# A change to a kernel

A Trainium2 kernel in raw Bass. Each change is traced through the code before it is run; then its result is given, and at the end why.

## The inputs

The reference program's inputs, by name, type and shape:

~~~text
x: float32 [625, 1024]
src: int32 [20625]
dst: int32 [20625]
edge_type_8: int32 [20625]
L0_gnn_weight: float32 [8, 1024, 1024]
L0_gnn_root: float32 [1024, 1024]
L0_gnn_bias: float32 [1024]
L0_gnn_w_gate: float32 [2048, 1024]
L0_gnn_b_gate: float32 [1024]
L0_ffn_weight_int8: int8 [1024, 1024]
L0_ffn_weight_scale: float32 [1024, 1]
L0_ffn_bias: float32 [1024]
L1_gnn_W: float32 [1024, 1024]
L1_gnn_b: float32 [1024]
L1_ffn_router_w: float32 [1024, 8]
L1_ffn_w1: float32 [8, 1024, 256]
L1_ffn_b1: float32 [8, 256]
L1_ffn_w2: float32 [8, 256, 1024]
L1_ffn_b2: float32 [8, 1024]
L1_ffn_sw1: float32 [1024, 256]
L1_ffn_sb1: float32 [256]
L1_ffn_sw2: float32 [256, 1024]
L1_ffn_sb2: float32 [1024]
~~~

## The kernel

This version passes the check below. Parts that the changes do not touch are left out, as marked.

~~~python
from contextlib import ExitStack
import numpy as np
import concourse.bass as bass
from concourse import mybir
F32 = mybir.dt.float32
F32R = mybir.dt.float32r
BF16 = mybir.dt.bfloat16
I32 = mybir.dt.int32
I8 = mybir.dt.int8
ALU = mybir.AluOpType
ACT = mybir.ActivationFunctionType
AX = mybir.AxisListType.X
N, D, R, E = 625, 1024, 8, 20625
P, C = 125, 5
NPAD = 626
HV = ((0, 314), (314, 312))
HX = D + 2
TH = HX // 3
RI = R * N
TILES = 164
TG = 4
HR = 112
NG = TILES // TG
# ... lines 24 to 27 left out
HC = CAP // 2
# ... lines 29 to 33 left out
RT = 10
SW = 2048
NHE = 8
NB = 8
WINDOWS = (0, 2, 4, 6)
SOLE = 10
ROWS = [[(slice(0, 128), c * P, 128)] for c in range(C - 1)] + [[(slice(0, 112), 500, 112), (slice(112, P), 612, 13)]]
HALF = (slice(0, 512), slice(512, D))
# ... lines 42 to 47 stand in the diff
    def up(self, *events):
        self.n += self.step
        for ev in events:
            self.value_of[ev] = (self.sem, self.n)
        return self.sem, self.step
class Waiter:
    def __init__(self, e):
        self.e, self.had = e, {}
    def wait_ge(self, sem, value):
        if self.had.get(id(sem), 0) < value:
            self.had[id(sem)] = value
            self.e.wait_ge(sem, value)
# ... lines 60 to 68 left out
class Banks:
    def __init__(self):
# ... lines 71 to 81 stand in the diff
        return b, old
    def drop(self, *names):
        for name in names:
            del self.held[name]
def gnn_ffn_kernel(nc, x, src, dst, typ, w_root, w_rel, w_gate, w_gnn, w_e1, w_e2, w_s1, w_s2, w_int8,
# ... lines 87 to 94 left out
    with ExitStack() as ctx:
        def sb(name, shape, dt, where=ctx):
            return where.enter_context(nc.sbuf_tensor(name, shape, dt))
        phx = ExitStack()
# ... lines 99 to 125 left out
        xTh = sb("xTh", [128, 8, NPAD], F32R)
        xTl = sb("xTl", [128, 8, NPAD], F32R)
# ... lines 128 to 140 stand in the diff
        identb = sb("identb", [128, 128], BF16)
# ... lines 142 to 155 left out
        rw = sb("rw", [128, 8, 8], F32)
# ... lines 157 to 162 stand in the diff
        Atot128 = sb("Atot", [128, C, N], F32, ph1)
        sb("hole1", [128, NHE * 514 - C * N], F32, ph1)
# ... lines 165 to 167 left out
        sb("hole2", [P, 9851 - NHE * 514 - C * N - 1024 - N], F32, ph1)
        Ar128 = sb("Ar", [128, 2, C, N], F32R, ph1)
# ... lines 170 to 175 stand in the diff
        kc = sb("kc", [128, TILES], F32, ph0)
        KR = sb("KR", [128, 4, TG * 128], F32, ph0)
        EQ = sb("EQ", [128, TG, TG * 128], BF16, ph0)
        later = sb("later", [128, (2 * TG - 1) * 128], BF16, ph0)
        cnt = sb("cnt", [128, TILES], F32, ph0)
        kd1 = sb("kd1", [128, TILES], F32, ph0)
# ... lines 182 to 187 stand in the diff
        uTl = sb("uTl", [128, 8, NPAD], F32R, ph3)
        sb("hole3", [P, 2 * C * D - 16 * NPAD], F32, ph3)
        X128 = sb("X", [128, C, D], F32, ph3)
        ph3.close()
        U, AT, BA, BB, Atot, Ar, X = (t[0:P] for t in (U128, AT128, BA128, BB128, Atot128, Ar128, X128))
# ... lines 193 to 215 left out
        def count(name, step=1):
            counts.append(Count(ctx.enter_context(nc.semaphore(name)), value_of, step))
            return counts[-1]
        def at(*event):
            return value_of[event] if known else value_of.get(event, (None, 0))
        product = count("products_done")
        a_hi, v_lo = count("act_high_parts"), count("dve_low_parts")
        a_row, v_row, p_row = count("act_done"), count("dve_done"), count("pool_done")
# ... lines 224 to 230 stand in the diff
        d_zero, d_slot = [count(f"adj_zeroed{i}", 16) for i in range(2)], count("slots_zeroed", 16)
# ... lines 232 to 235 left out
        d_he = [count(f"h_out{i}", 16) for i in range(NHE)]
# ... lines 237 to 242 left out
        d_sc = count("slots_filled", 16)
        d_xe = [count(f"slots_in{i}", 16) for i in range(4)]
        d_eo = [count(f"expert_out{i}", 16) for i in range(3)]
# ... lines 246 to 261 stand in the diff
        for hf in range(2):
# ... lines 263 to 269 left out
        for n in range(8):
# ... lines 271 to 273 left out
            if n == 6:
                group(w_e1[7], 128, *[("e1", 7, t) for t in range(4)])
# ... lines 276 to 295 stand in the diff
                e.copy(h, s).then_inc(*a_hi.up(*[("hi", t) for t in step(i)]))
                i = step(i)[-1] + 1
            split[0] = i
        def low_parts(e, on, to, split):
            i = split[0]
            while i < len(tiles) and step(i)[-1] < to:
                s, h, l = places(i)
                on.wait_ge(*at("hi", i))
                e.tensor_tensor(l, s, h.bitcast(F32), ALU.subtract).then_inc(*v_lo.up(*[("lo", t) for t in step(i)]))
                i = step(i)[-1] + 1
            split[0] = i
# ... lines 307 to 310 left out
        for a in range(0, NS * D // 128, 1534):
# ... lines 312 to 317 stand in the diff
        hs_stat = lambda k, c: (hsh[:, k, c * P:(c + 1) * P], hsl[:, k, c * P:(c + 1) * P])
# ... lines 319 to 328 left out
        own_tile = lambda j, hf: len(tiles) + 2 * j + hf
# ... lines 330 to 352 stand in the diff
            rows_in(U128, 0, d_x[0], ("x", 0))
# ... lines 354 to 359 left out
            on.wait_ge(*at("loaded", 0))
            rows_in(U128, 3, d_x[3], ("x", 3))
# ... lines 362 to 374 stand in the diff
                    on.wait_ge(*at("keys out"))
                    for kg in range(4):
                        e.dma_start(KR[:, kg, :], keyflat[kg * TG * 128:(kg + 1) * TG * 128].partition_broadcast(128)).then_inc(
# ... lines 378 to 428 left out
        def tensor(e, on):
            def turn(name, c, source, *ready):
                for q in range(2):
# ... lines 432 to 435 left out
                    for j in range(4):
                        k = 4 * q + j
# ... lines 438 to 453 stand in the diff
                        for ev in (*ready, *(old if k == 0 else ())):
                            on.wait_ge(*at(*ev))
                        ins = three(b, first + k, stat(k, c), k == 0, k == K - 1)
                        if k == K - 1:
                            ins.then_inc(*product.up((*name, c), *([("used", first + k)] if c == C - 1 else [])))
                        elif c == C - 1:
                            ins.then_inc(*product.up(("used", first + k)))
                banks.drop(*[(*name, c) for c in range(C)])
            def by_chunk(name, first, K, stat, freed, ready, between, middle):
                took = [banks.take((*name, c), freed(c)) for c in range(C)]
                for c, (b, old) in enumerate(took):
                    for k in range(K):
                        on.wait_ge(*at("lo", first + k))
                        for ev in (*ready(c), *(old if k == 0 else ())):
                            on.wait_ge(*at(*ev))
                        ins = three(b, first + k, stat(k, c), k == 0, k == K - 1)
                        if k == K - 1:
                            ins.then_inc(*product.up((*name, c), *([("used", first + k)] if c == C - 1 else [])))
                        elif c == C - 1:
                            ins.then_inc(*product.up(("used", first + k)))
                        if k == K // 2:
                            middle(c)
                    between(c)
            def end_chunks(name):
                banks.drop(*[(*name, c) for c in range(C)])
# ... lines 479 to 481 left out
            def keys_turned(c):
                if c == 1:
                    b, freed = banks.take(("keys",), ("key columns",))
                    for g in range(2):
                        on.wait_ge(*at("key rows"))
                        for ev in freed:
                            on.wait_ge(*at(*ev))
# ... lines 489 to 502 stand in the diff
# ... lines 503 to 529 left out
            took = [banks.take(("many", i)) for i in range(7)]
# ... lines 531 to 534 left out
            def gate_part(hf, k, c, b, old):
# ... lines 536 to 542 left out
                done = ([("gate", hf, c)] if k == 15 else []) + ([("used", i)] if c == C - 1 else [])
# ... lines 544 to 676 left out
                expert_in(n, (0,), tile["e1", n, 0], xeh[:, n % 2], xel[:, n % 2], (("xel", n, 1, 1),), lambda f, v: ("hm", n, f, v), True)
# ... lines 678 to 682 left out
                        i = tile["e2", n, hf, k]
# ... lines 684 to 827 left out
        def rest_products(e, on, freed):
# ... lines 829 to 839 left out
                    ins.then_inc(*g_pe.up(("g products", hf, k)))
# ... lines 841 to 847 stand in the diff
                e.activation(sm[:, 0, c:c + 1], mv[:, c, 1:2], ACT.Sqrt, bias=epst[:, 0:1]).then_inc(*a_row.up((name, "root", c)))
# ... lines 849 to 861 left out
            def pads(name, *ready):
                for t in (uTh, uTl):
                    for ev in ready:
                        on.wait_ge(*at(*ev))
                    e.activation(t[:, :, N:NPAD], onesf[:, 0:8].unsqueeze(2), ACT.Copy, scale=0.0).then_inc(*a_row.up((name,)))
            def key_rows(g):
                on.wait_ge(*at("equal", g - 4))
                e.dma_start(KR[:, g % 4, :], keyflat[g * TG * 128:(g + 1) * TG * 128].partition_broadcast(128)).then_inc(*d_kr[g % 4].up(("kr", g)))
            def adjacency_copy(r):
# ... lines 871 to 876 stand in the diff
                e.copy(ar_flat(r % 2), acb[r % 2]).then_inc(*a_row.up(("adj", r)))
            on.wait_ge(*at("eps"))
            e.activation(sm[:, 7, 0:1], epst[:], ACT.Sqrt).then_inc(*a_row.up(("table",)))
# ... lines 880 to 890 left out
            for c in range(2, C):
# ... lines 892 to 926 stand in the diff
                if q == 0 and 0 < r < R - 1:
                    adjacency_copy(r + 1)
            for ic in range(C):
                on.wait_ge(*at("adj turned", ic))
                e.copy(AT[:, ic, 0:4 * P], ps[0:P, banks.of["adj turn", ic, 0], 0:4 * P]).then_inc(*a_out.up(("at", ic, 0)))
# ... lines 932 to 957 left out
                on.wait_ge(*at("used", tile["gate", 1, 7]))
# ... lines 959 to 1021 left out
                    highs(tile["e1", n, t] + RT)
# ... lines 1023 to 1025 left out
                    highs(tile["e2", n, t // 2, t % 2] + RT)
# ... lines 1027 to 1072 left out
            for c in range(1, C):
                g = gathered[2 * c + 1]
                on.wait_ge(*at("back", 2 * c + 1))
                on.wait_ge(*at("comb"))
# ... lines 1077 to 1083 stand in the diff
                e.bn_stats(st[:, c, hf, :], source[:, c, HALF[hf]]).then_inc(*v_row.up((name, "stat", c, hf)))
            def begin(name, c):
                on.wait_ge(*at(name, "stat", c, 0))
                on.wait_ge(*at(name, "stat", c, 1))
# ... lines 1088 to 1118 left out
            def key_window(g):
                cols = slice(g * TG, (g + 1) * TG)
# ... lines 1121 to 1172 left out
            on.wait_ge(*at("n1", "f", C - 1))
            e.tensor_tensor(norm1[:, 0, :].unsqueeze(2), mv[:, :, 0:1], sm[:, 3, :].unsqueeze(2), ALU.mult).then_inc(*v_row.up(("first shift",)))
            e.tensor_scalar(norm1[:, 1, :], sm[:, 3, :], -1.0, None, ALU.mult).then_inc(*v_row.up())
            e.tensor_scalar(norm1[:, 2, :], sm[:, 3, :], 1.0, None, ALU.add).then_inc(*v_row.up())
# ... lines 1177 to 1200 stand in the diff
                if q == 0:
                    e.tensor_scalar(cn[:, r, c:c + 1], ps[0:P, b, 0:1], 1.0, None, ALU.max).then_inc(*v_out.up(("numbers", r, c)))
# ... lines 1203 to 1333 left out
                on.wait_ge(*at("used", tile["gate", 1, 7]))
# ... lines 1335 to 1418 left out
                    e.scalar_tensor_tensor(out=X[:, c, HALF[hf]], in0=ps[0:P, banks.of["sum", c, hf], :], scalar=deg[:, 3, c:c + 1], in1=X[:, c, HALF[hf]],
                                           op0=ALU.mult, op1=ALU.add).then_inc(*v_out.up(("x3", c, hf)))
# ... lines 1421 to 1493 left out
            e.tensor_reduce(sif[0:P], sv[:].rearrange("p k c n -> p (k c) n"), AX, ALU.add).then_inc(*v_row.up(("slot",)))
# ... lines 1495 to 1552 left out
                    lows(tile["e1", n, t] + RT)
# ... lines 1554 to 1556 left out
                    lows(tile["e2", n, t // 2, t % 2] + RT)
# ... lines 1558 to 1668 left out
        def pool(e, on):
# ... lines 1670 to 1701 left out
            for g in range(NG):
                to = adder(g)
# ... lines 1704 to 1714 left out
            def total(r):
                arf = ar_flat(r % 2).bitcast(F32)
                on.wait_ge(*at("adj", r))
                if r == 0:
                    on.wait_ge(*at("slot zero"))
                    for hf in range(2):
                        for c in range(C):
                            on.wait_ge(*at("h_out", R - 1, hf, c))
# ... lines 1723 to 1725 left out
                    e.tensor_tensor(flat, flat, arf, ALU.add).then_inc(*p_row.up(("total", r)))
# ... lines 1727 to 1732 stand in the diff
            for r in range(R):
# ... lines 1734 to 1757 left out
            e.iota(BA[:, 0:CAP], pattern=[[1, CAP]], base=NS7, channel_multiplier=0, **loose).then_inc(*p_row.up(("slot numbers",)))
            for c in range(C):
                for k in range(2):
                    on.wait_ge(*at("SI"))
                    on.wait_ge(*at("n4", "norm", c))
                    on.wait_ge(*at("slot zero"))
                    e.indirect_dma_start(xed, bass.IndirectOffsetOnAxis(ap=SI[:, k, c:c + 1], axis=0), U128[:, c, :], None).then_inc(*d_sc.up(("filled",)))
            def slots_in(n):
                for j in range(2):
                    q, row = xe_row(n, j)
# ... lines 1768 to 1784 left out
        def many_pool(e, on):
            for ev in many_starts:
                on.wait_ge(*at(*ev))
            for r in range(R):
# ... lines 1789 to 1794 left out
                before = None
                for hf in range(2):
                    for way in (5, 6):
                        for k in range(C):
# ... lines 1799 to 1803 left out
                            before = ("f spread", r, hf, way, k)
# ... lines 1805 to 1856 left out
    def up(w):
        return w.reshape(-1, 8, 128, 256).transpose(0, 2, 1, 3).reshape(-1, 128, 2048)
# ... lines 1859 to 1887 left out
~~~

## The check

Each version is built for the chip and then run in the instruction-level simulator with its race detector on. The run must end, and the outputs must be finite and agree with the reference within bounds. A version can fail by a data race, a semaphore race, a deadlock, NaN or inf, wrong values, a read of memory that it has not written, or a refusal by the build. The simulator fills memory that was never written with NaN and refuses most reads of bytes that still belong to an earlier tile. The race detector takes semaphore waits and drains, with what follows from them, as order. Queue order serves between TensorE's matmuls and transposes, except in the row-tile case below; on another engine it does not order a compute instruction's write after an earlier compute instruction's read, whatever the distance. It also counts as data races, when nothing orders them, two engines on one PSUM bank and 32-partition quadrant, reads included; two matmuls from different row tiles of one tiling mode into one bank and quadrant; and two Pool instructions in which different Q7 cores both read or both write the same 16 partitions, the cores being counted from each operand's start partition. A wait on an engine's compute instruction covers its earlier compute instructions. Most reads of SBUF or PSUM bytes last written under another tensor's name are refused, padding included.

## Change 1, to the kernel above

~~~diff
--- before.py
+++ after.py
@@ -42,6 +42,12 @@
 LV = ((0, 250), (250, 124), (374, 252))
 LATE = [(R - 2, 0), (R - 1, 0), (R - 2, 1), (R - 2, 2), (R - 1, 1), (R - 1, 2)]
 ORDER = [(r, q) for r in range(R - 2) for q in range(3)] + LATE
+UNITS = [*range(1, R + 1), 0]
+FAST = (6, 7, 8)
+KINDS = ("b11", "t2", "t3", "t1", "t4", "b21", "b22")
+FL = 4 * len(KINDS)
+KEYS_IN_FAST = (3, 10, 17, 24)
+S_AT = 3
 class Count:
     def __init__(self, sem, value_of, step=1):
         self.sem, self.value_of, self.step, self.n = sem, value_of, step, 0
@@ -71,11 +77,14 @@
         self.clear()
     def clear(self):
         self.turn, self.held, self.freed, self.of = 0, {}, [()] * NB, {}
-    def take(self, name, *freed):
-        while self.turn % NB in self.held.values():
-            self.turn += 1
-        b = self.turn % NB
-        self.turn += 1
+    def take(self, name, *freed, where=None):
+        if where is None:
+            while self.turn % NB in self.held.values():
+                self.turn += 1
+            where = self.turn % NB
+        assert where not in self.held.values()
+        b = where
+        self.turn = where + 1
         self.held[name] = self.of[name] = b
         old = self.freed[b]
         self.freed[b] = freed or old
@@ -128,13 +137,20 @@
         norm1 = sb("norm1", [P, 4, C], F32)
         rc = sb("rc", [P, R, C], F32)
         sb("holex", [128, 2 * C * D - 16 * NPAD - (4 + R) * C], F32)
+        Sx = sb("Sx", [128, 10, 4, P], F32R, phx)
+        phx.close()
         U128 = sb("U", [128, C, D], F32)
         stage = sb("stage", [128, 2, SW], F32)
         rh = sb("rh", [128, RT, 512], F32R)
         rl = sb("rl", [128, RT, 512], F32R)
         EOs = sb("EOs", [HC, 3, D], F32, phx)
         phx.close()
+        stageC = sb("stageC", [128, SW], F32, phx)
+        V2 = sb("V2", [128, 2, 512], F32, phx)
+        phx.close()
         AT128 = sb("AT", [128, C, N], F32R)
+        stageE = sb("stageE", [128, SW], F32, phx)
+        phx.close()
         BA128 = sb("BA", [128, D], F32)
         BB128 = sb("BB", [128, D], F32)
         ident = sb("ident", [128, 128], F32)
@@ -157,6 +173,8 @@
         rwh = sb("rwh", [128, 8, 8], F32R)
         rwl = sb("rwl", [128, 8, 8], F32R)
         b1s = sb("b1s", [128, 9, 2], F32)
+        V3 = sb("V3", [128, 2, 512], F32, phx)
+        phx.close()
         W8a = sb("W8a", [128, 4, D // 4], I32)
         ps = ctx.enter_context(nc.psum_tensor("ps", [128, NB, 512], F32))
         ph1 = ExitStack()
@@ -170,6 +188,8 @@
         ph1.close()
         ph0 = ExitStack()
         He = sb("He", [128, NHE, 514], F32, ph0)
+        V5 = sb("V5", [128, 512], F32, phx)
+        phx.close()
         er = [sb(f"er{i}", [128, 2, 128], I32, ph0) for i in range(3)]
         kr0 = sb("kr0", [HR, 2, 128], F32, ph0)
         kr1 = sb("kr1", [HR, 2, 128], F32, ph0)
@@ -182,6 +202,8 @@
         idx = sb("idx", [128, TILES], I32, ph0)
         dum = sb("dum", [128, TG], F32, ph0)
         Z = sb("Z", [128, 1534], F32, ph0)
+        Sy = sb("Sy", [128, 6, 4, P], F32R, ph0)
+        stageD = sb("stageD", [128, SW], F32, ph0)
         ph0.close()
         ph3 = ExitStack()
         uTh = sb("uTh", [128, 8, NPAD], F32R, ph3)
@@ -224,7 +246,7 @@
         a_out, v_out = count("act_evicted"), count("dve_evicted")
         f_pe, f_dve = count("many_products"), count("many_dve")
         g_pe, g_dve = count("rest_products"), count("rest_dve")
-        d_group = [count(f"weights{i}", 16) for i in range(2)]
+        d_group = [count(f"weights{i}", 16) for i in range(5)]
         d_x = [count(f"x_in{c}", 16) for c in range(C)]
         d_edge, d_key = count("edges_in", 16), count("keys_out", 16)
         d_ba, d_bb = count("row_a_in", 16), count("row_b_in", 16)
@@ -246,16 +268,44 @@
         d_g = [count(f"expert_back{i}", 16) for i in range(2 * C)]
         d_out = count("out_stored", 16)
         banks = Banks()
-        groups, tiles, tile = [], [], {}
-        def group(source, rows, *names, width=512):
+        groups, tiles, tile, vacant, latest = [], [], {}, [], {}
+        place = [stage[:, 0, :], stage[:, 1, :], stageC[:], stageD[:], stageE[:]]
+        stage_turn = [0]
+        def group(source, rows, *names, width=512, where=None):
+            if where is None:
+                where = stage_turn[0] % 2
+                stage_turn[0] += 1
+            g, mine = len(groups), []
             for t, name in enumerate(names):
                 tile[name] = len(tiles)
-                tiles.append((len(groups), t, rows, width))
-            groups.append((source, width, len(names)))
-        for q in range(4):
-            group(w_root[q], 128, *[("root", q // 2, q % 2 * 4 + t) for t in range(4)])
-        for q in range(4 * R):
-            group(w_rel[q], 128, *[("rel", q // 4, q % 4 // 2, q % 2 * 4 + t) for t in range(4)])
+                mine.append(len(tiles))
+                tiles.append((("loaded", g), where, t, rows, width))
+            groups.append((source, width, len(names), where, names[0] if names else None))
+            vacant.append([(part, i) for i in latest.get(where, []) for part in ("hi", "lo")])
+            latest[where] = mine
+            return g
+        def fast_group(u):
+            r, of = u - 1, {}
+            for kind, q, where in (("b11", 0, 0), ("b12", 2, 1), ("b22", 3, 2), ("b21", 1, 4)):
+                of[kind] = group(w_rel[4 * r + q], 128, where=where)
+                groups[of[kind]] = (w_rel[4 * r + q], 512, 4, where, ("fast", u, kind))
+            for kind in KINDS:
+                where = {"b11": 0, "t1": 0, "t3": 1, "b22": 2, "t2": 3, "t4": 3, "b21": 4}[kind]
+                latest[where] = []
+                for j in range(4):
+                    tile["fast", u, kind, j] = len(tiles)
+                    latest[where].append(len(tiles))
+                    came = ("loaded", of[kind]) if kind in of else ("made", u, kind, j // 2)
+                    tiles.append((came, where, j, 128, 512))
+            return of
+        fast_loads = {}
+        for u in UNITS:
+            if u in FAST:
+                fast_loads[u] = fast_group(u)
+            else:
+                for q in range(4):
+                    kind = ("root",) if u == 0 else ("rel", u - 1)
+                    group(w_root[q] if u == 0 else w_rel[4 * (u - 1) + q], 128, *[(*kind, q // 2, q % 2 * 4 + t) for t in range(4)])
         h_of = lambda r: hd[r].rearrange("p (c w) -> p c w", c=C)
         for r, q in ORDER:
             group(h_of(r)[:, :, q * TH:(q + 1) * TH], P, *[("h", r, q, k) for k in range(C)], width=TH)
@@ -276,20 +326,28 @@
         unit_tile = lambda unit, hf, k: tile[("root", hf, k) if unit == 0 else ("rel", unit - 1, hf, k)]
         Z0, G0, S1, H0 = tile["gate", 0, 0], tile["gnn", 0, 0], tile["s1", 0], tile["h", 0, 0, 0]
         in_h = range(H0, H0 + 3 * C * R)
-        slot = lambda i: (i + 1) % RT
+        slot = lambda i: (i - H0) % RT
+        F0 = {u: tile["fast", u, "b11", 0] for u in FAST}
+        out_order = []
+        for u in UNITS:
+            if u in FAST:
+                out_order += [(u, 1, 1), (u, 3, 1), (u, 1, 0), (u, 3, 0), (u, 0, 0), (u, 2, 0), (u, 4, 0), (u, 0, 1), (u, 2, 1), (u, 4, 1)]
+            elif u:
+                out_order += [(u, c, hf) for hf in range(2) for c in range(C)]
+        out_no = {name: s for s, name in enumerate(out_order)}
         def places(i):
-            g, t, rows, width = tiles[i]
+            _, where, t, rows, width = tiles[i]
             if i in in_h:
-                s, ring = stage[0:rows, g % 2, 0:C * TH].rearrange("p (k n) -> p k n", k=C), slice(slot(i), slot(i) + C)
+                s, ring = place[where][0:rows, 0:C * TH].rearrange("p (k n) -> p k n", k=C), slice(slot(i), slot(i) + C)
                 return s, rh[0:rows, ring, 0:TH], rl[0:rows, ring, 0:TH]
-            return stage[0:rows, g % 2, t * 512:(t + 1) * 512], rh[0:rows, slot(i), :], rl[0:rows, slot(i), :]
+            return place[where][0:rows, t * 512:(t + 1) * 512], rh[0:rows, slot(i), :], rl[0:rows, slot(i), :]
         def step(i):
             return range(i, i + C) if i in in_h else range(i, i + 1)
         def high_parts(e, on, to, split):
             i = split[0]
             while i < len(tiles) and step(i)[-1] < to:
                 s, h, _ = places(i)
-                on.wait_ge(*at("loaded", tiles[i][0]))
+                on.wait_ge(*at(*tiles[i][0]))
                 for t in step(i):
                     if t >= RT:
                         on.wait_ge(*at("used", t - RT))
@@ -312,6 +370,13 @@
             n = min(1534, NS * D // 128 - a)
             zeros.append((xev[:, a:a + n], Z[:, 0:n]))
         zeros.append((eod[NS7:NS7 + 128, :], Z[:, 0:D]))
+        def s_piece(n, p):
+            high = Sx[:, 2 * n + p, :, :]
+            low = Sx[:, 8 + p, :, :] if n == 0 else Sy[:, 2 * (n - 1) + p, :, :]
+            return high, low
+        s_raw = [V3[:, 0, 0:4 * P], V3[:, 1, 0:4 * P], V2[:, 0, 0:4 * P], V2[:, 1, 0:4 * P]]
+        s_raw = [t.rearrange("p (k n) -> p k n", k=4) for t in s_raw]
+        s_stat = lambda n, p, j: tuple(t[:, j, :] for t in s_piece(n, p))
         x_stat = lambda k, c: (xTh[:, k, c * P:(c + 1) * P], xTl[:, k, c * P:(c + 1) * P])
         u_stat = lambda k, c: (uTh[:, k, c * P:(c + 1) * P], uTl[:, k, c * P:(c + 1) * P])
         z_stat = lambda k, c: x_stat(k, c) if k < 8 else u_stat(k - 8, c)
@@ -330,23 +395,22 @@
         h_out = [("h_out", R - 1, hf, c) for hf in range(2) for c in range(C)]
         def sync(e, on):
             def load(g):
-                source, width, n = groups[g]
-                name = next(k for k, i in tile.items() if tiles[i][0] == g)
-                if g >= 2:
-                    for i in range(len(tiles)):
-                        if tiles[i][0] == g - 2:
-                            on.wait_ge(*at("hi", i))
-                            on.wait_ge(*at("lo", i))
+                source, width, n, where, name = groups[g]
+                for ev in vacant[g]:
+                    on.wait_ge(*at(*ev))
+                if name[0] == "fast" and name[2] == "b12" and name[1] != FAST[0]:
+                    for h in range(2):
+                        on.wait_ge(*at("made", name[1] - 1, "t3", h))
                 if name[0] == "h":
                     for c in range(C):
                         on.wait_ge(*at("h_out", name[1], min(name[2], 1), c))
-                if g in (tiles[tile["e1", 2, 0]][0], tiles[tile["e2", 0, 0, 0]][0]):
+                if name in (("e1", 2, 0), ("e2", 0, 0, 0)):
                     on.wait_ge(*at("slots_in", 0, 1))
-                to = stage[:, g % 2, 0:n * width]
+                to = place[where][:, 0:n * width]
                 if name[0] == "h":
                     to = to.rearrange("p (k n) -> p k n", k=n)
-                e.dma_start(to, source).then_inc(*d_group[g % 2].up(("loaded", g)))
-            first = lambda *name: tiles[tile[name]][0]
+                e.dma_start(to, source).then_inc(*d_group[where].up(("loaded", g)))
+            first = lambda *name: tiles[tile[name]][0][1]
             def rows_in(to, c, sem, *events):
                 for place, row, n in ROWS[c]:
                     e.dma_start(to[place, c, :], x[row:row + n, :]).then_inc(*sem.up(*events))
@@ -362,13 +426,18 @@
             on.wait_ge(*at("loaded", 1))
             on.wait_ge(*at("last rows zero"))
             rows_in(U128, 4, d_x[4], ("x", 4))
-            on.wait_ge(*at("x", 3))
-            e.dma_start(BA128[:], rbias.partition_broadcast(128)).then_inc(*d_ba.up(("rbias",)))
             def adjacency_in(r):
                 on.wait_ge(*at("adj", r - 2))
                 e.dma_start(acr[r % 2], adjacency(r, 0)).then_inc(*d_adj[r % 2].up(("acb first", r)))
             for g in range(2, first("h", 0, 0, 0)):
                 load(g)
+                if g == first("root", 0, 4):
+                    for j in range(4):
+                        for part in ("hi", "lo"):
+                            on.wait_ge(*at(part, tile["fast", FAST[-1], "b21", j]))
+                    for h in range(2):
+                        on.wait_ge(*at("made", FAST[-1], "t4", h))
+                    e.dma_start(BA128[:], rbias.partition_broadcast(128)).then_inc(*d_ba.up(("rbias",)))
                 if g == 3:
                     on.wait_ge(*at("key rows"))
                     e.dma_start(keyd.rearrange("(g p) q -> p g q", g=2), kr1[:]).then_inc(*d_key.up(("keys out",)))
@@ -438,16 +507,16 @@
                         ins = e.transpose(ps[:, b, j * P:(j + 1) * P], source[:, c, k * 128:(k + 1) * 128], ident[0:P, 0:P])
                     ins.then_inc(*product.up((name, "turned", c, q)))
                     banks.drop((name, "turn", c, q))
-            def three(b, i, stats, first, last):
-                rows, width = tiles[i][2:]
+            def three(b, i, stats, first, last, again=False):
+                rows, width = tiles[i][3:]
                 mh, ml = rh[0:rows, slot(i), 0:width], rl[0:rows, slot(i), 0:width]
                 sh, sl = stats
                 parts = [(sh, mh), (sh, ml)] + ([(sl, mh)] if sl is not None else [])
                 for n, (a, m) in enumerate(parts):
-                    ins = e.matmul(ps[0:P, b, 0:width], a, m, start=first and n == 0, stop=last and n == len(parts) - 1)
+                    ins = e.matmul(ps[0:P, b, 0:width], a, m, start=first and n == 0, stop=last and n == len(parts) - 1, skip_group_check=again)
                 return ins
-            def by_tile(name, first, K, stat, freed, ready=()):
-                took = [banks.take((*name, c), freed(c)) for c in range(C)]
+            def by_tile(name, first, K, stat, freed, ready=(), where=None):
+                took = [banks.take((*name, c), freed(c), where=where[c] if where else None) for c in range(C)]
                 for k in range(K):
                     for c, (b, old) in enumerate(took):
                         on.wait_ge(*at("lo", first + k))
@@ -489,14 +558,76 @@
                         rows = (HR, TILES - HR)[g]
                         e.transpose(ps[:, b, g * HR:g * HR + rows], kr1[0:rows, g, :], ident[0:rows, 0:rows]).then_inc(*product.up(("keys turned",)))
                     banks.drop(("keys",))
-            for unit in range(R + 1):
+            def fast_unit(u, of):
+                t0 = F0[u]
+                last = lambda kind: tile["fast", u, kind, 3]
+                def part(kind, j, role, stat, start, stop, *ready):
+                    i = tile["fast", u, kind, j]
+                    b, old = held[role]
+                    on.wait_ge(*at("lo", i))
+                    for ev in (*ready, *(old if start else ())):
+                        on.wait_ge(*at(*ev))
+                    return three(b, i, stat, start, stop, kind in ("t4", "b21", "b22"))
+                def ends(ins, kind, j, role, last_role):
+                    done = ([("fast", u, kind, role)] if j == 3 else []) + ([("used", tile["fast", u, kind, j])] if role == last_role else [])
+                    if done:
+                        ins.then_inc(*product.up(*done))
+                held = {}
+                for p in range(2):
+                    held["W", p] = banks.take(("fast", u, "W", p), ("he", u, 2 * p, 0), where=of.get(("W", p)))
+                held["E", 1] = banks.take(("fast", u, "E", 1), ("he", u, 4, 0), where=of.get(("E", 1)))
+                for p in range(2):
+                    held["X", p] = banks.take(("fast", u, "X", p), ("v2", u, p), where=of.get(("X", p)))
+                for p in range(2):
+                    held["Y", p] = banks.take(("fast", u, "Y", p), ("he", u, 2 * p + 1, 0), where=of.get(("Y", p)))
+                for j in range(4):
+                    for p in range(2):
+                        ends(part("b11", j, ("W", p), x_stat(j, 2 * p), j == 0, j == 3), "b11", j, ("W", p), ("E", 1))
+                    ends(part("b11", j, ("E", 1), x_stat(j, 4), j == 0, j == 3), "b11", j, ("E", 1), ("E", 1))
+                for j in range(4):
+                    for p in range(2):
+                        ends(part("t2", j, ("X", p), s_stat(1, p, j), j == 0, j == 3, ("s lo", 1, p)), "t2", j, ("X", p), ("X", 1))
+                banks.drop(("fast", u, "X", 0), ("fast", u, "X", 1))
+                for j in range(4):
+                    for p in range(2):
+                        ends(part("t3", j, ("Y", p), s_stat(2, p, j), j == 0, j == 3, ("s lo", 2, p)), "t3", j, ("Y", p), ("Y", 1))
+                held["Z", 0] = banks.take(("fast", u, "Z", 0), ("he", u, 0, 1), where=of.get(("Z", 0)))
+                held["Z", 1] = banks.take(("fast", u, "Z", 1), ("he", u, 2, 1), where=held["X", 0][0])
+                held["E", 2] = banks.take(("fast", u, "E", 2), ("he", u, 4, 1), where=held["X", 1][0])
+                for j in range(4):
+                    for p in range(2):
+                        ends(part("t1", j, ("Z", p), s_stat(0, p, j), j == 0, j == 3, ("s lo", 0, p)), "t1", j, ("Z", p), ("E", 2))
+                    ends(part("t1", j, ("E", 2), x_stat(j, 4), j == 0, j == 3), "t1", j, ("E", 2), ("E", 2))
+                for j in range(4):
+                    for p in range(2):
+                        ends(part("t4", j, ("Y", p), x_stat(4 + j, 2 * p + 1), False, j == 3, ("v3", u, p)), "t4", j, ("Y", p), ("Y", 1))
+                for j in range(4):
+                    for p in range(2):
+                        ends(part("b21", j, ("W", p), x_stat(4 + j, 2 * p), False, j == 3, ("v1", u, p)), "b21", j, ("W", p), ("E", 1))
+                    ends(part("b21", j, ("E", 1), x_stat(4 + j, 4), False, j == 3, ("v5", u)), "b21", j, ("E", 1), ("E", 1))
+                for j in range(4):
+                    for p in range(2):
+                        ends(part("b22", j, ("Z", p), s_stat(3, p, j), False, j == 3, ("s lo", 3, p), ("he", u, 2 * p + 1, 1)), "b22", j, ("Z", p), ("E", 2))
+                    ends(part("b22", j, ("E", 2), x_stat(4 + j, 4), False, j == 3), "b22", j, ("E", 2), ("E", 2))
+                banks.drop(*[("fast", u, *role) for role in held if role[0] != "X"])
+                return {role: b for role, (b, _) in held.items()}
+            had = {}
+            for n, unit in enumerate(UNITS):
+                if unit in FAST:
+                    of = {} if not had else {("W", 0): had["Y", 0], ("W", 1): had["Y", 1], ("E", 1): had["W", 0], ("X", 0): had["W", 1], ("X", 1): had["E", 1],
+                                             ("Y", 0): had["Z", 0], ("Y", 1): had["Z", 1], ("Z", 0): had["E", 2]}
+                    had = fast_unit(unit, of)
+                    continue
                 for hf in range(2):
-                    freed = lambda c, unit=unit, hf=hf: ("u" if unit == 0 else "he", unit, c, hf) if unit else ("u", 0, c, hf)
+                    freed = lambda c, unit=unit, hf=hf: ("he", unit, c, hf) if unit else ("u", 0, c, hf)
                     first = unit_tile(unit, hf, 0)
-                    if unit == 0 and hf == 0:
-                        by_chunk(("unit", 0, 0), first, 8, x_stat, freed, lambda c: (("n1", "lo", c, 1),), keys_turned,
+                    if n == 0 and hf == 0:
+                        by_chunk(("unit", unit, 0), first, 8, x_stat, freed, lambda c: (("n1", "lo", c, 1),), keys_turned,
                                  lambda c: turn("n1", c + 1, U, ("n1", "norm", c + 1)) if 1 <= c < C - 1 else None)
-                        end_chunks(("unit", 0, 0))
+                        end_chunks(("unit", unit, 0))
+                    elif had:
+                        roles = [("Y", 0), ("Y", 1), ("W", 0), ("W", 1), ("E", 1)] if hf == 0 else [("Z", 0), ("Z", 1), ("E", 2), ("Y", 0), ("Y", 1)]
+                        by_tile(("unit", unit, hf), first, 8, x_stat, freed, where=[had[role] for role in roles])
                     else:
                         by_tile(("unit", unit, hf), first, 8, x_stat, freed)
             u_turn = lambda c: turn("un", c, U, *[("u", R, c, q) for q in range(3)])
@@ -841,7 +972,60 @@
             on.wait_ge(*at("g x", 1))
         def scalar(e, on):
             split = [0]
-            highs = lambda to: high_parts(e, on, to, split)
+            def h_store(u, c, hf):
+                n = out_no[u, c, hf]
+                on.wait_ge(*at("he", u, c, hf))
+                if hf == 0:
+                    to, rows = h_of(u - 1)[:, c, 0:514], He[:, n % NHE, :]
+                else:
+                    to, rows = h_of(u - 1)[:, c, 514:HX], He[:, n % NHE, 2:514]
+                e.dma_start(to, rows).then_inc(*d_he[n % NHE].up(("he slot", n), ("h_out", u - 1, hf, c)))
+            def h_copy(u, c, hf, b, *ready):
+                n = out_no[u, c, hf]
+                on.wait_ge(*at(*ready))
+                if n >= NHE:
+                    on.wait_ge(*at("he slot", n - NHE))
+                on.wait_ge(*at("he edge"))
+                e.copy(He[0:P, n % NHE, 2:514], ps[0:P, b, :]).then_inc(*a_out.up(("he", u, c, hf)))
+            def fast_between(i):
+                for u in FAST:
+                    if i - F0[u] == 13:
+                        for p in range(2):
+                            on.wait_ge(*at("fast", u, "b11", ("W", p)))
+                            on.wait_ge(*at("s lo", 3, 1))
+                            if u != FAST[0]:
+                                on.wait_ge(*at("he", u - 1, 2 * p, 1))
+                            e.copy(V2[0:P, p, :], ps[0:P, banks.of["fast", u, "W", p], :]).then_inc(*a_out.up(("v1", u, p)))
+                        on.wait_ge(*at("fast", u, "b11", ("E", 1)))
+                        on.wait_ge(*at("key sum"))
+                        if u != FAST[0]:
+                            on.wait_ge(*at("he", u - 1, 4, 1))
+                        e.copy(V5[0:P, :], ps[0:P, banks.of["fast", u, "E", 1], :]).then_inc(*a_out.up(("v5", u)))
+                    if i - F0[u] == 27:
+                        for p in range(2):
+                            h_store(u, 2 * p + 1, 1)
+                    if i - F0[u] == 31:
+                        for p in range(2):
+                            h_store(u, 2 * p + 1, 0)
+                    if i - F0[u] == 33:
+                        for p in range(2):
+                            h_copy(u, 2 * p, 0, banks.of["fast", u, "W", p], "fast", u, "b21", ("W", p))
+                        h_copy(u, 4, 0, banks.of["fast", u, "E", 1], "fast", u, "b21", ("E", 1))
+                        for c in (0, 2, 4):
+                            h_store(u, c, 0)
+                    if i - F0[u] == 39:
+                        for c in (0, 2, 4):
+                            h_store(u, c, 1)
+            def highs(to):
+                while split[0] < to and split[0] < len(tiles):
+                    i = split[0]
+                    fast_between(i)
+                    high_parts(e, on, step(i)[-1] + 1 if step(i)[-1] < to else i, split)
+                    if split[0] == i:
+                        break
+            def s_high(n, p):
+                on.wait_ge(*at("s raw", n, p))
+                e.copy(s_piece(n, p)[0], s_raw[n]).then_inc(*a_row.up(("s hi", n, p)))
             def root(name, c):
                 on.wait_ge(*at(name, "mv", c))
                 on.wait_ge(*at("eps"))
@@ -871,6 +1055,7 @@
                 on.wait_ge(*at("acb", r))
                 if r == 0:
                     on.wait_ge(*at("slot zero"))
+                    on.wait_ge(*at("fast", FAST[-1], "b22", ("E", 2)))
                 if r >= 2:
                     on.wait_ge(*at("spread", r - 2, 2, C - 1))
                     on.wait_ge(*at("total", r - 2))
@@ -892,35 +1077,35 @@
                 root("n1", c)
                 turned("n1", c, xTh)
             highs(10)
-            g, s = 0, 0
-            for unit in range(R + 1):
+            g = 0
+            def next_key_rows(g):
+                if g < NG - 1:
+                    if g == 0:
+                        key_rows(4)
+                    if g + 5 < NG:
+                        key_rows(g + 5)
+                return g + 1
+            for n, unit in enumerate(UNITS):
+                if unit in FAST:
+                    for l in range(FL):
+                        highs(F0[unit] + l + RT)
+                        if l in KEYS_IN_FAST:
+                            g = next_key_rows(g)
+                    continue
                 for hf in range(2):
-                    if unit or hf:
+                    if n or hf:
                         for k in range(8):
                             highs(unit_tile(unit, hf, k) + RT)
-                            if k % 8 in WINDOWS and g < NG - 1:
-                                if g == 0:
-                                    key_rows(4)
-                                if g + 5 < NG:
-                                    key_rows(g + 5)
-                                g += 1
-                    if unit == R and hf == 1:
+                            if k % 8 in WINDOWS:
+                                g = next_key_rows(g)
+                            if n == S_AT and k % 2:
+                                s_high((4 * hf + k // 2) % 4, hf)
+                    if unit == 0 and hf == 1:
                         adjacency_copy(0)
-                    for c in range(C):
-                        if unit:
-                            on.wait_ge(*at("unit", unit, hf, c))
-                            if s >= NHE:
-                                on.wait_ge(*at("he slot", s - NHE))
-                            on.wait_ge(*at("he edge"))
-                            e.copy(He[0:P, s % NHE, 2:514], ps[0:P, banks.of["unit", unit, hf, c], :]).then_inc(*a_out.up(("he", unit, c, hf)))
-                        if unit:
-                            on.wait_ge(*at("he", unit, c, hf))
-                            if hf == 0:
-                                to, rows = h_of(unit - 1)[:, c, 0:514], He[:, s % NHE, :]
-                            else:
-                                to, rows = h_of(unit - 1)[:, c, 514:HX], He[:, s % NHE, 2:514]
-                            e.dma_start(to, rows).then_inc(*d_he[s % NHE].up(("he slot", s), ("h_out", unit - 1, hf, c)))
-                            s += 1
+                    if unit:
+                        for c in range(C):
+                            h_copy(unit, c, hf, banks.of["unit", unit, hf, c], "unit", unit, hf, c)
+                            h_store(unit, c, hf)
             adjacency_copy(1)
             for r, q in ORDER[:-2]:
                 highs(tile["h", r, q, 0] + RT)
@@ -1077,7 +1262,102 @@
                 e.activation(g[0:P], g[0:P], ACT.Copy, scale=gs[:, 6, c:c + 1]).then_inc(*a_row.up(("back scaled", c)))
         def vector(e, on):
             split = [0]
-            lows = lambda to: low_parts(e, on, to, split)
+            def summed(u, kind, h, a, b, to, *ready):
+                for ev in ready:
+                    on.wait_ge(*at(*ev))
+                cols = slice(1024 * h, 1024 * h + 1024)
+                e.tensor_tensor(place[to][:, cols], place[a][:, cols], place[b][:, cols], ALU.add).then_inc(*v_row.up(("made", u, kind, h)))
+            def split_off(u, kind, h):
+                return [(part, tile["fast", u, kind, 2 * h + j]) for part in ("hi", "lo") for j in range(2)]
+            def h_made(u, c, hf, b, v, op, *ready):
+                n = out_no[u, c, hf]
+                for ev in ready:
+                    on.wait_ge(*at(*ev))
+                if n >= NHE:
+                    on.wait_ge(*at("he slot", n - NHE))
+                on.wait_ge(*at("he edge"))
+                e.tensor_tensor(He[0:P, n % NHE, 2:514], ps[0:P, b, :], v, op).then_inc(*v_out.up(("he", u, c, hf)))
+            def fast_before(i):
+                for u in FAST:
+                    if i - F0[u] == 17:
+                        for p in range(2):
+                            on.wait_ge(*at("fast", u, "t2", ("X", p)))
+                            on.wait_ge(*at("v1", u, p))
+                            e.tensor_tensor(V2[0:P, p, :], ps[0:P, banks.of["fast", u, "X", p], :], V2[0:P, p, :], ALU.add).then_inc(*v_out.up(("v2", u, p)))
+                    if i - F0[u] == 21:
+                        for p in range(2):
+                            on.wait_ge(*at("fast", u, "t3", ("Y", p)))
+                            on.wait_ge(*at("v2", u, p))
+                            on.wait_ge(*at("s lo", 1, 1))
+                            if u != FAST[0]:
+                                on.wait_ge(*at("he", u - 1, 2 * p + 1, 1))
+                            e.tensor_tensor(V3[0:P, p, :], ps[0:P, banks.of["fast", u, "Y", p], :], V2[0:P, p, :], ALU.add).then_inc(*v_out.up(("v3", u, p)))
+                    if i - F0[u] == 25:
+                        for p in range(2):
+                            h_made(u, 2 * p + 1, 1, banks.of["fast", u, "Z", p], V3[0:P, p, :], ALU.subtract, ("fast", u, "t1", ("Z", p)), ("v3", u, p))
+                    if i - F0[u] == 29:
+                        for p in range(2):
+                            h_made(u, 2 * p + 1, 0, banks.of["fast", u, "Y", p], V2[0:P, p, :], ALU.add, ("fast", u, "t4", ("Y", p)), ("v2", u, p))
+                    if i - F0[u] == 37:
+                        for p in range(2):
+                            h_made(u, 2 * p, 1, banks.of["fast", u, "Z", p], V2[0:P, p, :], ALU.subtract, ("fast", u, "b22", ("Z", p)), ("v2", u, p))
+                        h_made(u, 4, 1, banks.of["fast", u, "E", 2], V5[0:P, :], ALU.subtract, ("fast", u, "b22", ("E", 2)), ("v5", u))
+            def fast_after(i):
+                for u in FAST:
+                    of = fast_loads[u]
+                    if i - F0[u] == 1:
+                        summed(u, "t1", 0, 0, 1, 0, ("loaded", of["b12"]), *split_off(u, "b11", 0))
+                    if i - F0[u] == 3:
+                        summed(u, "t1", 1, 0, 1, 0, ("loaded", of["b12"]), *split_off(u, "b11", 1))
+                        for h in range(2):
+                            summed(u, "t2", h, 0, 2, 3, ("loaded", of["b22"]), ("made", u, "t1", h), *(split_off(u - 1, "t4", h) if u != FAST[0] else ()))
+                    if i - F0[u] == 5:
+                        summed(u, "t3", 0, 1, 2, 1, ("made", u, "t1", 0))
+                        summed(u, "t4", 0, 3, 4, 3, ("loaded", of["b21"]), *split_off(u, "t2", 0))
+                    if i - F0[u] == 7:
+                        summed(u, "t3", 1, 1, 2, 1, ("made", u, "t1", 1))
+                        summed(u, "t4", 1, 3, 4, 3, ("loaded", of["b21"]), *split_off(u, "t2", 1))
+            def lows(to):
+                while split[0] < to and split[0] < len(tiles):
+                    i = split[0]
+                    if step(i)[-1] >= to:
+                        break
+                    fast_before(i)
+                    low_parts(e, on, step(i)[-1] + 1, split)
+                    fast_after(i)
+            def half_of(c, kh):
+                return [t[:, 4 * kh:4 * kh + 4, c * P:(c + 1) * P].bitcast(F32) for t in (xTh, xTl)]
+            def s_low(n, p):
+                on.wait_ge(*at("s hi", n, p))
+                h, l = s_piece(n, p)
+                e.tensor_tensor(l, s_raw[n], h.bitcast(F32), ALU.subtract).then_inc(*v_row.up(("s lo", n, p)))
+            def s_op(out, a, b, op, after, *ready):
+                for ev in ready:
+                    on.wait_ge(*at(*ev))
+                e.tensor_tensor(out, a, b, op).then_inc(*v_row.up(after))
+            def s_made(n, p):
+                t0, t1, t2, t3 = s_raw
+                (h11, l11), (h12, l12), (h21, l21), (h22, l22) = half_of(2 * p, 0), half_of(2 * p, 1), half_of(2 * p + 1, 0), half_of(2 * p + 1, 1)
+                if n == 0:
+                    if p:
+                        s_low(3, p - 1)
+                    before = (("s lo", 0, p - 1), ("s lo", 1, p - 1), ("s lo", 3, p - 1)) if p else (("n1", "lo", C - 1, 1), ("n1", "turned", C - 1, 1))
+                    s_op(t0, h21, h22, ALU.subtract, ("s one", 0, p), *before)
+                    s_op(t1, l21, l22, ALU.subtract, ("s two", 0, p))
+                    s_op(t0, t0, t1, ALU.add, ("s raw", 0, p), ("s one", 0, p), ("s two", 0, p))
+                if n == 1:
+                    s_op(t1, t0, h11, ALU.subtract, ("s one", 1, p), ("s raw", 0, p))
+                    s_op(t1, t1, l11, ALU.subtract, ("s raw", 1, p), ("s one", 1, p))
+                    s_low(0, p)
+                if n == 2:
+                    s_op(t2, h11, h21, ALU.subtract, ("s one", 2, p), *([("s lo", 2, p - 1)] if p else []))
+                    s_op(t3, l11, l21, ALU.subtract, ("s two", 2, p))
+                    s_op(t2, t2, t3, ALU.add, ("s raw", 2, p), ("s one", 2, p), ("s two", 2, p))
+                    s_low(1, p)
+                if n == 3:
+                    s_op(t3, t1, h12, ALU.add, ("s one", 3, p), ("s raw", 2, p))
+                    s_op(t3, t3, l12, ALU.add, ("s raw", 3, p), ("s one", 3, p))
+                    s_low(2, p)
             def stats(name, c, hf, source, *ready):
                 for ev in ready:
                     on.wait_ge(*at(*ev))
@@ -1177,24 +1457,35 @@
             on.wait_ge(*at("first shift"))
             e.tensor_scalar(norm1[:, 3, :], norm1[:, 0, :], -1.0, None, ALU.mult).then_inc(*v_row.up(("first kept",)))
             g = 0
-            for unit in range(R + 1):
+            for n, unit in enumerate(UNITS):
+                if unit in FAST:
+                    for l in range(FL):
+                        lows(F0[unit] + l + RT)
+                        if l in KEYS_IN_FAST and g < NG:
+                            key_window(g)
+                            g += 1
+                    continue
                 for hf in range(2):
-                    if unit or hf:
+                    if n or hf:
                         for k in range(8):
                             lows(unit_tile(unit, hf, k) + RT)
                             if k % 8 in WINDOWS and g < NG:
                                 key_window(g)
                                 g += 1
-                    for c in range(C):
-                        b = banks.of["unit", unit, hf, c]
-                        if unit == 0 and hf == 0 and c == C - 1:
-                            key_window(g)
-                            g += 1
-                        if unit == 0:
+                            if n == S_AT and k % 2:
+                                s_made((4 * hf + k // 2) % 4, hf)
+                        if n == S_AT and hf:
+                            s_low(3, 1)
+                    elif n == 0:
+                        key_window(g)
+                        g += 1
+                    if unit == 0:
+                        for c in range(C):
                             on.wait_ge(*at("unit", 0, hf, c))
                             on.wait_ge(*at("rbias"))
                             on.wait_ge(*at("n1", "turned", C - 1, 1))
-                            e.tensor_tensor(U[:, c, HALF[hf]], ps[0:P, b, :], BA[:, HALF[hf]], ALU.add).then_inc(*v_out.up(("u", 0, c, hf)))
+                            e.tensor_tensor(U[:, c, HALF[hf]], ps[0:P, banks.of["unit", 0, hf, c], :], BA[:, HALF[hf]], ALU.add).then_inc(*v_out.up(("u", 0, c, hf)))
+            assert g == NG
             def spread(r, q, c):
                 b, (cols, to) = banks.of["spread", r, q, c], PARTS[q]
                 on.wait_ge(*at("spread", r, q, c))
@@ -1727,6 +2018,10 @@
             for r in range(2):
                 on.wait_ge(*at("added", NG - 2))
                 on.wait_ge(*at("added", NG - 1))
+                for c in (0, 2, 4):
+                    on.wait_ge(*at("he", FAST[-1], c, 1))
+                for j in range(4):
+                    on.wait_ge(*at("lo", tile["fast", FAST[-1], "b22", j]))
                 e.dma_start(acr[r], adjacency(r, 0)).then_inc(*d_adj_first[r].up(("acb first", r)))
             for r in range(2):
                 second_adder(r)
~~~

### Trace

1. The hunks, in order.
- Constants: `UNITS` puts unit 0 last; `FAST = (6, 7, 8)`; `FL = 28`.
- `Banks.take` gains `where`, with an assert.
- New SBUF names through `phx`: `Sx`, `stageC`, `V2`, `stageE`, `V3`, `V5`; in `ph0`: `Sy`, `stageD`.
- `d_group` grows from 2 to 5 semaphores.
- `group`/`fast_group`: five staging places, `vacant` and `latest` lists.
- `slot` becomes `(i - H0) % RT`; `out_order` numbers the `He` slots.
- `s_piece`, `s_raw`, `s_stat`: views of `Sx`, `Sy`, `V2`, `V3`.
- `sync`: `load` waits on `vacant[g]`; the `rbias` DMA moves later.
- `tensor`: `fast_unit`, banks by role, `skip_group_check`.
- `scalar`: `fast_between`, `s_high`, one wait in `adjacency_copy`.
- `vector`: `summed`, `fast_before`, `fast_after`, `s_made`; the `U` eviction comes last.
- `pool`: waits before the first `acr` loads.

2. Aliasing. A tensor opened in `phx` and closed at once leaves its bytes to what follows, as `EOs` does. Per partition:
- `Sx` is 10·4·125·4 = 20000 B inside `U128` (20480 B).
- `stageC` (8192 B) plus `V2` (4096 B) fit inside `AT128` (12500 B).
- `stageE` (8192 B) covers `BA128` and `BB128` exactly.
- `V3` (4096 B) covers `W8a`; `V5` covers `er` and the start of `kr0`.
- Only `Sy` (12000 B) and `stageD` (8192 B) lengthen `ph0`. The total cannot be formed; lines 165 to 167 and others are left out.

3. Tile numbers. Units 1 to 5 hold 16 tiles each, 0 to 79. `F0` is 80, 108, 136; the root takes 164 to 179, so `H0` = 180. The h tiles step by 5 from slot 0 and stay inside a ring of 10.

4. Key windows against `assert g == NG` (41). Position n=0 gives 1 + 4, n=1 to 4 give 32, total 37. Unit 6 adds 4 at l = 3, 10, 17, 24, total 41. The assert holds. The last window runs at l=24, while `V5` is written at offset 13 behind `"key sum"`; that event and the last readers of `er`/`kr0` are left out.

5. Banks. Unit 6 holds W0, W1, E1, X0, X1, Y0, Y1 (seven); X is dropped, Z0 takes the bank after Y1, and Z1, E2 reuse the X banks. Unit 7 maps eight roles onto the eight distinct banks of `had`. The root's first half takes Y0, Y1, W0, W1, E1; the second takes Z0, Z1, E2, Y0, Y1 after `banks.drop`. No assert fires.

6. Mid-group bank reads. ScalarE reads W after `("fast", u, "b11", ("W", p))`, and `b21` resumes only behind `("v1", u, p)`. Y resumes behind `("v3", u, p)`, E1 behind `("v5", u)`, Z behind `("he", u, 2p+1, 1)`. The Trainium skill, "PSUM — Partial Sum Buffer", allows a synchronised read of a partial sum inside a group. Each role owns its bank, so no `start` clears another group's bits.

7. Arithmetic. With rows A1, A2 (chunks 2p, 2p+1): S1 = A21−A22, S2 = S1−A11, S3 = A11−A21, S4 = S2+A12. T1 = B11+B12, T2 = T1+B22, T3 = B12+B22, T4 = T2+B21. V2 = A11B11 + S2T2.
- C21 = S3T3 + A22T4 + V2: the B11 terms give A11+A21−A22−A11+A22 = A21, the B21 term A22, the B12 and B22 terms cancel to 0. Correct.
- C22 = S1T1 − (S3T3+V2) = A21B12 + A22B22. Correct.
- C12 = S1T1 + S4B22 − V2 = A11B12 + A12B22. Correct.
- Chunk 4: xT1 + x'B22 − xB11. Correct.
Sums are float32 before the high/low split, so the error grows little.

8. Staging places, write after read.
- t1 into place 0 waits `split_off(u, "b11", h)`.
- Loading b11 of u+1 waits hi and lo of the t1 tiles of u (offsets 12 to 15); those low parts follow t2's read of place 0 at offset 3, and a wait covers earlier instructions.
- t3 into place 1 waits `("made", u, "t1", h)`, its earlier reader. `vacant` for b12 of unit 6 is unit 5's last group on place 1; later units wait on the t3 tiles.
- b22 and b21 loads wait on their split tiles of u−1, later on VectorE than the t3 and t4 reads.
- t2 into place 3 waits `split_off(u - 1, "t4", h)`; t4 waits `split_off(u, "t2", h)`.
All close. Each place has one load in flight on its own semaphore.

9. `s_made` on VectorE. For n=0, p=0 the waits cover the `n1` turns, so `Sx` overwrites `U` after its reads. At n=3 the write of `t3` waits `("s raw", 2, p)`, which read it. At p=1, n=0, `before` covers `s lo` 0, 1, 3, and `s lo 3` follows the read of `t1` at n=3. At n=1 the rewrite of `t1` waits `("s raw", 0, p)`. At n=2, p=1, `t3` is rewritten after `s lo 3, 0` was already waited. `s_low` follows `s hi`, so ScalarE's reads are covered too.

10. `V2` and `V3` reuse. The v1 copy waits `("s lo", 3, 1)` and `("he", u-1, 2p, 1)`, the last reader of `V2[p]`. The v3 write waits `("he", u-1, 2p+1, 1)`, its only reader. `V5` waits `("he", u-1, 4, 1)`. Every read in the fast units is `[0:P]`, as written.

11. Queue cycles, offsets from F0. ScalarE at 13 needs the b11 products (tiles 0 to 3); at 27 it needs VectorE at 25, which needs t1 (tiles 12 to 15) and earlier highs. VectorE at 29 needs t4 (16 to 19), at 37 b22 (24 to 27); ScalarE at 33 needs b21 (20 to 23). TensorE's b22 needs offset 25, b21 needs 13, and the next unit's b11 needs the Y banks from 29 and W0 from 33, while ScalarE's high at 38 first needs that b11. The tile at 32 (t2) is made after low 31, needing b12 and b22 loaded: b22's `vacant` is lows 24 to 27. All point backwards. For `to` up to 180 each `highs(to)` ends with `split[0] == to`, so each hook fires once; the h stretch starts at 180, past offset 39 of unit 8 (175).

12. `He` slots. In a fast unit positions 0,1 are stored at 27, 2,3 at 31, 4 to 6 at 33, 7 to 9 at 39. Position 8 (VectorE, 37) waits position 0's store; the next unit's position 0 waits position 2. No cycle. Slots step through n mod 8 in issue order, each behind the previous store.

13. After the fast units. `U` is rewritten at unit 0 behind `("unit", 0, hf, c)`, a later TensorE event than all `Sx` reads. The `rbias` DMA waits b21's hi, lo and `made t4`, the readers of `stageE`. `adjacency_copy(0)` waits the last b22 product, covering `Sy`. The `acr` loads wait the last b22 lows, which follow the t4 lows of `stageD`; ScalarE's t4 highs precede them through `on.wait_ge(*at("hi", i))`. The `AT` copy comes behind `"adj turned"`. First writes to `BB`, `W8a` and the `acr` layout are left out.

14. Weighing. No printed line gives a fault. The open points are unprinted: space in `ph0`, early loads into `W8a` or `BB`, and the `V5` alias. The riskiest new access is the resumed accumulation into bank Z after VectorE's read, closed by the wait on `("he", u, 2 * p + 1, 1)`. The forecast is a pass, with a data race on an aliased buffer as the first alternative.

Verdict before the run: it passes the check (chance of passing: 62 in 100).

### Result

The version read memory that it had not written, or went out of bounds.

~~~text
RuntimeError: Attempt to read data for sbuf tensor U (id: 46) accessed memory that's potentially conflicting with
  - Sx (line 106, 
~~~

## Why change 1 failed

Another version passed the same check. Against the failing version:

~~~diff
--- before.py
+++ after.py
@@ -266,7 +266,7 @@
         d_xe = [count(f"slots_in{i}", 16) for i in range(4)]
         d_eo = [count(f"expert_out{i}", 16) for i in range(3)]
         d_g = [count(f"expert_back{i}", 16) for i in range(2 * C)]
-        d_out = count("out_stored", 16)
+        d_out, d_pad = count("out_stored", 16), count("u_rows_in", 16)
         banks = Banks()
         groups, tiles, tile, vacant, latest = [], [], {}, [], {}
         place = [stage[:, 0, :], stage[:, 1, :], stageC[:], stageD[:], stageE[:]]
@@ -438,6 +438,9 @@
                     for h in range(2):
                         on.wait_ge(*at("made", FAST[-1], "t4", h))
                     e.dma_start(BA128[:], rbias.partition_broadcast(128)).then_inc(*d_ba.up(("rbias",)))
+                if g == first("root", 1, 4):
+                    on.wait_ge(*at("fast", FAST[-1], "b22", ("E", 2)))
+                    e.dma_start(U128[P:128, :, :], x[0:3 * C, :].rearrange("(p c) d -> p c d", c=C)).then_inc(*d_pad.up(("u rows",)))
                 if g == 3:
                     on.wait_ge(*at("key rows"))
                     e.dma_start(keyd.rearrange("(g p) q -> p g q", g=2), kr1[:]).then_inc(*d_key.up(("keys out",)))
@@ -2056,6 +2059,7 @@
                     on.wait_ge(*at("SI"))
                     on.wait_ge(*at("n4", "norm", c))
                     on.wait_ge(*at("slot zero"))
+                    on.wait_ge(*at("u rows"))
                     e.indirect_dma_start(xed, bass.IndirectOffsetOnAxis(ap=SI[:, k, c:c + 1], axis=0), U128[:, c, :], None).then_inc(*d_sc.up(("filled",)))
             def slots_in(n):
                 for j in range(2):
~~~

`Sx` is `[128, 10, 4, P]` on the bytes of `U128`, and `s_high` and `s_low` write all 128 partitions of it. Per partition that is 20000 of 20480 B: chunks 0 to 3 (16384 B) and 3616 B of chunk 4. The unit-0 eviction writes `U[:, c, HALF[hf]]` with `U = U128[0:P]`, so only partitions 0 to 124 return to the name `U`. Partitions 125 to 127 stay last written as `Sx`.

The message names the tensors, not the instruction. The repair points to the reader: `indirect_dma_start(xed, ..., U128[:, c, :], None)` reads 128 partitions and is the only instruction that is given a wait on `"u rows"`. The deciding rule comes from the check: most reads of bytes last written under another tensor's name are refused, padding included. In the passing kernel those rows kept the name `U`: `rows_in` loads 128 rows for chunks 0 to 3, and chunk 4 likely gets them from `"last rows zero"`.

The repair's DMA into `U128[P:128, :, :]`, behind `("fast", FAST[-1], "b22", ("E", 2))`, rewrites the three partitions after the last `Sx` product. The scatter waits `"u rows"`. This removes the foreign bytes with arbitrary rows of `x`, so the rows are likely padding and only the checker objects; `SI` for those partitions is not printed, and a chip run is not run.

The trace in hindsight. Step 13 went wrong: "`U` is rewritten at unit 0 behind `("unit", 0, hf, c)`". It checked the order of the write and assumed that the write covered the alias. It never compared partitions. Step 2 placed `Sx` inside `U128` by bytes per partition only. Step 2 also said falsely that `V5` covers `er` and the start of `kr0`: `V5` is 2048 B and each of the three `er` tensors is 1024 B, so it covers `er0` and `er1` only; this had no part in the failure.

Three printed lines showed the gap: `sb("Sx", [128, 10, 4, P], ...)`, `U ... = (t[0:P] for t in (U128, ...))`, and the scatter's source `U128[:, c, :]`. That scatter was visited by no step. Step 14 therefore said falsely that "No printed line gives a fault".

Step 13 also credited the t4 lows with covering `stageD`; they do, through the b22 lows. The counts in steps 3 and 4 (`F0` 80, 108, 136; `H0` 180; 41 windows) recount correctly. The trace named no second fault, and the repair leaves its other lines unchanged.

To carry over. When a new tensor is laid over an existing one, list every later read of the old name with its partition range. Check that a write under the old name covers that full range, including padding partitions beyond a `[0:P]` view.
